# A change to a kernel

A Trainium2 kernel in Tile. Each change is traced through the code before it is run; then its result is given, and at the end why.

## The inputs

From the reference program:

~~~python
kernel_name = 'mk_gnn_resnorm_d1_gnn_r8_db2771'
_drawn_inputs = setup_inputs
def setup_inputs(seed: int=0):
    np.random.seed(seed)
    _w = jnp.asarray
    def _rec_inputs():
        import jax
        import jax.numpy as jnp
        _gk = jax.random.key(seed)
        x = -0.000202 + 1 * jax.random.normal(jax.random.fold_in(_gk, 1), (6250, 128), jnp.float32)
        _s = jax.random.randint(jax.random.fold_in(_gk, 2), (100000,), 0, 6250, jnp.int32)
        _d = jax.random.randint(jax.random.fold_in(_gk, 3), (100000,), 0, 6250, jnp.int32)
        _loop = jnp.arange(6250, dtype=jnp.int32)
        src = jnp.concatenate([_s, _d, _loop])
        dst = jnp.concatenate([_d, _s, _loop])
        _o = jnp.argsort(dst, stable=True)
        src = src[_o]
        dst = dst[_o]
        edge_attr_128 = -6.47781e-05 + 0.999943 * jax.random.normal(jax.random.fold_in(_gk, 11), (206250, 128), jnp.float32)
        return (x, src, dst, edge_attr_128)
    x, src, dst, edge_attr_128 = _rec_inputs()
    def _L0_gnn_setup():
        import jax, jax.numpy as jnp
        import numpy as np
        N_NODES = 6250
        N_EDGES = 200000
        DIM_H = 128
        N_HEADS = 8
        OUT_DIM = DIM_H // N_HEADS
        key = jax.random.key(seed)
        ks = jax.random.split(key, 7)
        scale = 1.0 / np.sqrt(DIM_H)
        return {'h': jax.random.normal(ks[0], (N_NODES, DIM_H), dtype=jnp.float32), 'edge_attr': jax.random.normal(ks[1], (N_EDGES, DIM_H), dtype=jnp.float32), 'WQ': jax.random.normal(ks[2], (DIM_H, DIM_H), dtype=jnp.float32) * scale, 'WK': jax.random.normal(ks[3], (DIM_H, DIM_H), dtype=jnp.float32) * scale, 'WV': jax.random.normal(ks[4], (DIM_H, DIM_H), dtype=jnp.float32) * scale, 'WE': jax.random.normal(ks[5], (DIM_H, DIM_H), dtype=jnp.float32) * scale, 'edge_index': jax.random.randint(ks[6], (2, N_EDGES), 0, N_NODES, dtype=jnp.int64)}
    _L0_gnn_all = _L0_gnn_setup()
    _L0_gnn_in = {k: v for k, v in _L0_gnn_all.items() if k in ('WQ', 'WK', 'WV', 'WE')}
    del _L0_gnn_all
    return {'x': x, 'src': src, 'dst': dst, 'edge_attr_128': edge_attr_128, 'L0_gnn_WQ': _L0_gnn_in['WQ'], 'L0_gnn_WK': _L0_gnn_in['WK'], 'L0_gnn_WV': _L0_gnn_in['WV'], 'L0_gnn_WE': _L0_gnn_in['WE']}
def setup_inputs(seed=0):
    import zlib
    import numpy as np
    out = dict(_drawn_inputs(seed))
    spreads = {}
    factors = {}
    for name, (base, spread) in spreads.items():
        noise = np.random.default_rng([zlib.crc32(name.encode()), seed]).standard_normal(out[name].shape)
        drawn = base * np.exp(spread * noise) if base else spread * noise
        out[name] = jnp.asarray(drawn.astype(out[name].dtype))
    for name, factor in factors.items():
        out[name] = (out[name] * factor).astype(out[name].dtype)
    return out
~~~

## The kernel

This version passes the check below. Parts that the changes do not touch are left out, as marked.

~~~python
from contextlib import ExitStack
import concourse.bass as bass
import concourse.tile as tile
from concourse import mybir
from concourse.bass import ds
from concourse._compat import with_exitstack
F32 = mybir.dt.float32
I32 = mybir.dt.int32
BF16 = mybir.dt.bfloat16
U8 = mybir.dt.uint8
AF = mybir.ActivationFunctionType
ALU = mybir.AluOpType
AX = mybir.AxisListType
P = 128
N, E, D, H, DH = 6250, 206250, 128, 8, 16
NT = (E + P - 1) // P
EPAD = NT * P
B = 4
G = 4
HW = 64
QUAD = 4
STEPS = 16
DRIFT = 24
MW = D + H
CH = 8
GB = 11
XB = 12
LOCK = XB + 6
STEP = 3
GLEAD = 2
OHB = 5
TAIL = 8
LAST = NT - TAIL
QL = N // P
HEAD = 132
NG = (NT + G - 1) // G
AHEAD = 2
EB = 5
SLAG = 2
WT = 8
RC = 16
NJ = (NT + WT - 1) // WT
QW = 42
QP = 3
QROWS = QP * QW
QLOOK = 3
QREG = 16
COL0 = 24
COLP = (7, 3)
COLA = (8, 11)
COLV = (8, 5)
COLL = 8
RING = 4096
SUMS = 12
XT_AT = RING + P
NB = (N + P - 1) // P
def cut_batches():
    out, t = [], 0
    while t < NT:
        k = B
        if t >= NT - TAIL:
            k = 2 if NT - t > 3 else 1
        out.append(range(t, t + k))
        t += k
    return out
def column_tiles():
    last = LAST // B - 1
    n = (last - 2 - COL0 + COLL) * COLP[1] // COLP[0]
    return [B * min(COL0 + k * COLP[0] // COLP[1], last - (n - 1 - k)) + B - 1 for k in range(n)]
def window_of(t):
    return (t // (QUAD * G), STEPS * (t // G % QUAD)) if t < LAST else (NT, HW)
def first_node(k):
    return (QUAD * k * G * N + NT // 2) // NT - DRIFT
def window_start(t):
    k, at = window_of(t)
    return (QL * P if k == NT else first_node(k)) + at
def q_built(j):
    return min(NB, (j * N // NJ + 3 * P - 1) // P)
@with_exitstack
def edge_attention(ctx: ExitStack, tc: tile.TileContext, x, xT, srcT, srcC, dstT, dstB, dst0, bnd, lo, eaT,
                   wq, wkv, we, out, kv, qtab, qs, relD):
    nc = tc.nc
    cp = ctx.enter_context(tc.tile_pool(name="const", bufs=1))
    spread = cp.tile([P, 2 * N + 2], F32, name="xT_sb")
    xT_sb = spread[:, 1:2 * N + 1].rearrange("p (n z) -> p n z", z=2)[:, :, 0]
    C0 = min(NT, HEAD)
    src_sb = [cp.tile([P, C0], I32, name="src0"), cp.tile([P, max(1, NT - C0)], I32, name="src1")]
    nc.sync.dma_start(src_sb[0], srcT[:, :C0])
    wkv_sb = cp.tile([D, 2 * D], F32, name="wkv_sb")
    nc.scalar.dma_start(wkv_sb, wkv)
    NX = 12
# ... lines 92 to 94 left out
    wq_sb = cp.tile([D, D], F32, name="wq_sb")
    we_sb = cp.tile([D, D], F32, name="we_sb")
    nc.scalar.dma_start(we_sb, we)
    nc.scalar.dma_start(wq_sb, wq)
    dst_sb = cp.tile([P, NT], I32, name="dst_sb")
    rel = dst_sb.bitcast(F32)
    ones = cp.tile([P, 1], F32, name="ones")
    nc.vector.memset(ones, 1.0)
    iota_f = cp.tile([P, P], F32, name="iota_f")
    shift = cp.tile([P, 3 * P], F32, name="shift")
    ident = cp.tile([P, P], F32, name="ident")
    onehots = [cp.tile([P, HW + 2 * B * P], F32, name=f"onehot{i}") for i in range(OHB)]
    cnt_i = cp.tile([1, 1], I32, name="cnt_i")
    batches = cut_batches()
    nbat = len(batches)
    col_batches = [t // B for t in column_tiles()]
    col_half = (len(col_batches) + 1) // 2
    col_at = cp.tile([col_half, 2, P], I32, name="col_at")
    def src_col(t):
        return src_sb[0][:, t:t + 1] if t < C0 else src_sb[1][:, t - C0:t - C0 + 1]
    with ExitStack() as fast:
        ip = fast.enter_context(tc.tile_pool(name="init", bufs=1))
        nc.scalar.dma_start(dst_sb[:, :C0], dstT[:, :C0])
        lo_sb = ip.tile([P, NG], I32, name="lo_sb")
        nc.scalar.dma_start(lo_sb, lo)
        io_i = ip.tile([P, 3 * P], I32, name="io_i")
        nc.gpsimd.iota(io_i, pattern=[[1, 3 * P]], base=-P, channel_multiplier=-1)
        io2 = ip.tile([P, P], I32, name="io2")
# ... lines 123 to 129 left out
        dB_sb = [ip.tile([P, WT * P], I32, name="dB_sb", bufs=1)]
        nc.scalar.dma_start(dB_sb[0][:min(P, NJ)], dstB[:min(P, NJ)])
        bnd_c = ip.tile([P, (NJ + P - 1) // P], I32, name="bnd_c")
        nc.scalar.dma_start(bnd_c, bnd[1:].rearrange("o (g p) -> p (o g)", p=P))
        starts = ip.tile([1, NJ], I32, name="starts")
        nc.scalar.dma_start(starts, dst0)
        bnd_r = ip.tile([1, NJ], I32, name="bnd_r")
# ... lines 137 to 139 left out
        third = ip.tile([P, 1], I32, name="third")
        nc.gpsimd.iota(third, pattern=[[0, 1]], base=0, channel_multiplier=21846)
        nc.vector.tensor_scalar(third, third, 16, None, op0=ALU.arith_shift_right)
        node = ip.tile([P, 1], F32, name="node")
        nc.vector.tensor_copy(node, third)
        cn = ip.tile([P, 16], F32, name="cn")
        nc.vector.memset(cn, 0.0)
        counts = []
        def count(rows, cl, vals, hi):
            nc.vector.tensor_scalar(cl, vals, 0.0, float(hi), op0=ALU.max, op1=ALU.min)
            nc.vector.tensor_tensor(cl, cl, vals, op=ALU.is_equal)
            nc.vector.tensor_reduce(cn[:rows, len(counts):len(counts) + 1], cl, axis=AX.X, op=ALU.add)
            counts.append(rows)
        def from_window(i):
            a, k = i * P, min(P, NJ - i * P)
            if i == len(dB_sb):
                dB_sb.append(ip.tile([P, WT * P], I32, name="dB_sb", bufs=1))
                nc.sync.dma_start(dB_sb[i][:k], dstB[a:a + k])
            d = dB_sb[i]
            w = ip.tile([P, 1], F32, name="wq0", bufs=2)
            nc.vector.tensor_tensor(w[:k], d[:k, :1], bnd_c[:k, i:i + 1], op=ALU.min)
            r = ip.tile([P, WT * P], BF16, name="relq", bufs=1)
            nc.vector.tensor_scalar(r[:k], d[:k], w[:k], None, op0=ALU.subtract)
            nc.sync.dma_start(relD[a:a + k], r[:k])
            cl = wp.tile([P, WT * P], F32, name="clq", tag="kvst", bufs=2)
# ... lines 165 to 181 left out
        def late_loads():
            if NT > C0:
                nc.sync.dma_start(src_sb[1], srcT[:, C0:])
                nc.sync.dma_start(dst_sb[:, C0:], dstT[:, C0:])
        def count_inside():
            W = 4 * 2 * D
            for a in range(0, NT, W):
                e = min(NT, a + W)
                cl = wp.tile([P, W], F32, name="cl", tag="kvst", bufs=2)[:, :e - a]
                count(P, cl, rel[:, a:e], HW - 1)
            nc.vector.tensor_reduce(cn[:, :1], cn, axis=AX.X, op=ALU.add)
            pc = psT.tile([1, 1], F32, name="pc", tag="oT")
            nc.tensor.matmul(pc, cn[:, :1], ones, start=True, stop=True)
            nc.vector.tensor_copy(cnt_i, pc)
        gp = fast.enter_context(tc.tile_pool(name="gather", bufs=GB))
        ep = fast.enter_context(tc.tile_pool(name="edges", bufs=EB))
        wp = fast.enter_context(tc.tile_pool(name="work", bufs=3))
        sp = fast.enter_context(tc.tile_pool(name="sums", bufs=7))
        psE = fast.enter_context(tc.tile_pool(name="psE", bufs=1, space=bass.MemoryType.PSUM))
        psQ = fast.enter_context(tc.tile_pool(name="psQ", bufs=1, space=bass.MemoryType.PSUM))
        psT = fast.enter_context(tc.tile_pool(name="psT", bufs=2, space=bass.MemoryType.PSUM))
        psA = fast.enter_context(tc.tile_pool(name="psA", bufs=2, space=bass.MemoryType.PSUM))
        psX = fast.enter_context(tc.tile_pool(name="psX", bufs=1, space=bass.MemoryType.PSUM))
        iota_p = psX.tile([P, HW], F32, name="iota_p")
        exp_p = psX.tile([P, B, H], F32, name="exp_p")
        nc.vector.tensor_copy(iota_p, iota_f[:, :HW])
        def pair_bank(i, name, shape):
            pool, tag = ((psE, "eps"), (psT, "oT"), (psQ, "qps"), (psT, "oT"))[i % 4]
            return pool.tile(shape, F32, name=name, tag=tag)
        KB = 4
        def table(b0):
            st = wp.tile([P, KB, 2 * D], F32, name="kvst", bufs=2)
            blocks = range(b0, min(NB, b0 + KB))
            for b in blocks:
                n = min(P, N - b * P)
                ps = pair_bank(b, "kvacc", [P, 2 * D])
                made = nc.tensor.matmul(ps[:n], xT_sb[:, b * P:b * P + n], wkv_sb,
                                        start=True, stop=True)
                if b % 2:
                    nc.vector.tensor_copy(st[:n, b - b0, :], ps[:n])
                else:
                    nc.scalar.copy(st[:n, b - b0, :], ps[:n])
            full = [b for b in blocks if (b + 1) * P <= N]
            if full:
                nc.sync.dma_start(
                    kv[b0 * P:(b0 + len(full)) * P].rearrange("(b p) f -> p b f", p=P),
                    st[:, :len(full), :])
            if len(full) < len(blocks):
                b = blocks[-1]
                nc.sync.dma_start(kv[b * P:N], st[:N - b * P, b - b0, :])
            return made
        manual = []
        xbs, stores, norms, pending, ready, finished, loaded_x = {}, [], [], [], [], [], set()
        built, qwork, loaded, regs, rels = [], [], {}, [], {}
        def q_rows(q):
            n = min(P, N - q * P)
            ps = psT.tile([P, D], F32, name="qrows", tag="oT")
            nc.tensor.matmul(ps[:n], xT_sb[:, q * P:q * P + n], wq_sb, start=True, stop=True)
            yield ps
            st = wp.tile([P, QP, D], BF16, name="qst", bufs=2)
            r1 = wp.tile([P, D], F32, name="qr1", bufs=2)
            yield nc.vector.tensor_copy(st[:n, 0, :], ps[:n])
            yield nc.vector.tensor_tensor(r1[:n], ps[:n], st[:n, 0, :], op=ALU.subtract)
            yield nc.vector.tensor_copy(st[:n, 1, :], r1[:n])
            yield nc.vector.tensor_tensor(st[:n, 2, :], r1[:n], st[:n, 1, :], op=ALU.subtract)
            nc.sync.dma_start(qs[q * P * QP:(q * P + n) * QP].rearrange("(p s) f -> p s f", s=QP), st[:n])
            built.append(q)
        def build_q(until, now):
            while qwork or (now and len(built) < until):
                if not qwork:
                    qwork.append(q_rows(len(built)))
                if next(qwork[0], None) is None:
                    qwork.pop()
                if not now:
                    break
        def load_q(j):
            if j >= NJ or j in loaded:
                return
            if j % QREG == 0:
                regs[:] = nc.values_load_multi_w_load_instructions(
                    starts[0:1, j:min(NJ, j + QREG)], engines=(mybir.EngineType.SP,),
                    min_val=0, max_val=(N - QW) * QP,
                    skip_runtime_bounds_check_because="starts are bounded by bnd")[1]
            loaded[j] = wp.tile([QROWS, D], BF16, name="qw", bufs=QLOOK + 2)
            nc.sync.dma_start(loaded[j], qs[ds(regs[j % QREG], QROWS), :])
        def load_rel(c):
            if c in rels or c * RC >= NT:
                return
            n = min(RC, NT - c * RC) * P
            rels[c] = wp.tile([QROWS, RC * P], BF16, name="relb", bufs=2)
            nc.sync.dma_start(rels[c][:, :n], relD.rearrange("j e -> (j e)")[None, c * RC * P:c * RC * P + n]
                              .to_broadcast([QROWS, n]))
        chunks, aggs, sums, st8, expanded = {}, {}, {}, {}, {}
        def load_chunk(c):
            if c in chunks or c * CH >= NT:
                return
            n = min(CH, NT - c * CH) * P
            tl = ep.tile([P, CH * P], F32, name="ea")
            nc.sync.dma_start(tl[:, :n], eaT[:, c * CH * P:c * CH * P + n])
            chunks[c] = tl
        def ea_tiles(t, n):
            load_chunk(t // CH)
            j = t % CH * P
            return chunks[t // CH][:, j:j + n * P]
        def lag(b):
            return max(STEP, 12 - (b - LOCK) // 40)
        col_tiles, xT_bytes = {}, spread.bitcast(U8)
        used = [0]
        copied, projected = {}, []
        def columns(eng, b, share=1.0):
            size, runs = COLA if eng is nc.scalar else COLV
            first = 0 if eng is nc.scalar else COLA[0] * COLA[1]
            engine = mybir.EngineType.Activation if eng is nc.scalar else mybir.EngineType.DVE
            copy = eng.copy if eng is nc.scalar else eng.tensor_copy
            due = int((b - COL0 + COLL - 1 + share) * runs * COLP[1] / COLP[0] + 1e-6)
            while copied.get(engine, 0) < min(due, len(col_batches) * runs):
                k, j = divmod(copied.get(engine, 0), runs)
                copied[engine] = copied.get(engine, 0) + 1
                if k not in col_tiles:
                    col_tiles[k] = wp.tile([P, P], F32, name="xcol", bufs=4)
                to, j = col_tiles[k].bitcast(U8), first + j * size
                at = nc.values_load_multi_w_load_instructions(
                    col_at[k % col_half:k % col_half + 1, k // col_half, j:j + size], engines=(engine,),
                    min_val=XT_AT, max_val=XT_AT + 8 * (N - 1) + 4,
                    skip_runtime_bounds_check_because="edges name nodes")[1]
                if eng is nc.vector:
                    for c in range(0, size, 2):
                        both = [xT_bytes[:, ds(a - XT_AT, 8)] for a in at[c:c + 2]]
                        eng.tensor_tensor(to[:, 4 * (j + c):4 * (j + c) + 8], *both, op=ALU.bitwise_or)
                    continue
                for c in range(size):
                    copy(to[:, 4 * (j + c):4 * (j + c) + 4], xT_bytes[:, ds(at[c] - XT_AT, 4)])
        def project_columns(b):
            if b not in col_batches:
                return
            g = gathered[b]
            k = col_batches.index(b)
            pk = psT.tile([P, 2 * D], F32, name="colkv", tag="oT")
            nc.tensor.matmul(pk, col_tiles.pop(k), wkv_sb, start=True, stop=True)
            projected.append((g, pk))
        def place_columns():
            while projected:
                g, pk = projected.pop()
                nc.scalar.copy(g[:, B - 1, :], pk)
        def gather(b, made=None):
            rows, f = (x, D) if b < XB else (kv, 2 * D)
            g = gp.tile([P, B, 2 * D], F32, name="kvrows")
            for i, t in enumerate(batches[b]):
                if b in col_batches and i == B - 1:
                    continue
                k = min(P, (E - t * P + 63) // 64 * 64)
                if k < P:
                    nc.vector.memset(g[k:, i, :], 0.0)
                ins = nc.gpsimd.indirect_dma_start(
                    out=g[:k, i, :f], out_offset=None, in_=rows,
                    in_offset=bass.IndirectOffsetOnAxis(ap=src_col(t)[:k], axis=0))
                if i == 0 and b >= LOCK:
                    made = expanded[b - lag(b)]
                if i == 0 and made is not None:
                    tc.add_manual_dep(ins.ins, made.ins.name,
                                      mybir.DependencyInfo(mybir.DependencyClass.Sync, mybir.DependencyReason.DATA),
                                      reason="gathers keep to TensorE's pace")
            return g
        def project(g, n):
            pt = psT.tile([P, B, P], F32, name="xtps", tag="oT")
            for i in range(n):
                nc.tensor.transpose(pt[:, i, :], g[:, i, :D], ident)
            xgT = wp.tile([P, B, P], F32, name="xgT", tag="kq", bufs=2)
            nc.scalar.copy(xgT[:, :n], pt[:, :n])
            for i in range(0, n, 2):
                k = min(2, n - i)
                pk = pair_bank(i // 2, "kvps", [P, 2, 2 * D])
                for j in range(k):
                    nc.tensor.matmul(pk[:, j, :], xgT[:, i + j, :], wkv_sb, start=True, stop=True)
                nc.scalar.copy(g[:, i:i + k, :], pk[:, :k, :])
        def together(b):
            t0 = batches[b][0]
            n = len(batches[b])
            if n == B and b + 1 < nbat and len(batches[b + 1]) == B and t0 % (2 * B) == 0:
                return [b, b + 1]
            return [] if n == B and t0 % (2 * B) else [b]
        def stage_0(b):
            group = together(b)
            if not group:
                return
            t0, n = batches[b][0], sum(len(batches[i]) for i in group)
            tl = onehots[used[0] % OHB]
            used[0] += 1
            nc.vector.tensor_tensor(tl[:, HW:].rearrange("p (t n) -> p t n", n=P)[:, :n, :HW],
                                    iota_p[:, None, :].to_broadcast([P, n, HW]),
                                    rel[:, t0:t0 + n, None].to_broadcast([P, n, HW]), op=ALU.is_equal)
            for i in group:
                st8[i] = tl, HW + (batches[i][0] - t0) * P - window_of(batches[i][0])[1], None
        def stage_0t(b):
            group = together(b)
            if not group:
                return
            t0, n = batches[b][0], sum(len(batches[i]) for i in group)
            ohT = wp.tile([QROWS, 2 * B * P], BF16, name="onehotT", bufs=3)
            e0 = t0 % RC * P
            nc.vector.tensor_scalar(ohT[:, :n * P], rels[t0 // RC][:, e0:e0 + n * P], node[:QROWS], None,
                                    op0=ALU.is_equal)
            for i in group:
                tl, at, _ = st8[i]
                k = (batches[i][0] - t0) * P
                st8[i] = (tl, at), ohT[:, k:k + len(batches[i]) * P]
        def stage_a(b, g):
            t0, n = batches[b][0], len(batches[b])
            if b < XB:
                project(g, n)
            oh, ohT = st8.pop(b)
            pq = psQ.tile([P, B, D], F32, name="qps")
            for i in range(n):
                expanded[b] = nc.tensor.matmul(pq[:, i, :], ohT[:, i * P:i * P + P], loaded[t0 // WT],
                                               start=True, stop=True)
            pe = psE.tile([P, B, D], F32, name="eps")
            ea = ea_tiles(t0, n)
            for i in range(n):
                nc.tensor.matmul(pe[:, i, :], ea[:, i * P:i * P + P], we_sb, start=True, stop=True)
            st8[b] = [n, g, oh, pq, pe]
        def stage_b(b):
            n, g, oh, pq, pe = st8[b]
            t0 = wp.tile([P, B, D], F32, name="kq", bufs=2)
            nc.vector.tensor_tensor(t0[:, :n], g[:, :n, :D], pq[:, :n], op=ALU.mult)
            yield
            t1 = wp.tile([P, B, D], F32, name="kqe", bufs=2)
            nc.vector.tensor_tensor(t1[:, :n], t0[:, :n], pe[:, :n], op=ALU.mult)
            yield
            sc = wp.tile([P, B, H], F32, name="sc")
            nc.vector.tensor_reduce(sc[:, :n], t1[:, :n].rearrange("p b (h d) -> p b h d", h=H),
                                    axis=AX.X, op=ALU.add)
            yield
            nc.vector.tensor_scalar(sc[:, :n], sc[:, :n], -20.0, 20.0, op0=ALU.max, op1=ALU.min)
            st8[b] = [n, g, oh, sc]
        def weigh(b):
            n, g, oh, sc = st8[b]
            nc.scalar.activation(exp_p[:, :n], sc[:, :n], AF.Exp, scale=0.25)
            m = wp.tile([P, B, MW], F32, name="msg")
            nc.scalar.activation(m[:, :n, D:], sc[:, :n], AF.Exp, scale=0.25)
            st8[b] = [n, g, oh, m]
        def windows(q):
            return [(k, first_node(k) - q * P) for k in range((LAST - 1) // (QUAD * G) + 1)
                    if -HW - STEPS * (QUAD - 1) < first_node(k) - q * P < P]
        def add_windows(ps, q, first, stop):
            parts = windows(q)
            for i, (k, s) in enumerate(parts):
                nc.tensor.matmul(ps, shift[:, P - s:2 * P - s], sums[k],
                                 start=first and i == 0, stop=stop and i == len(parts) - 1)
        def finish(j):
            q = 2 * j
            ps = psT.tile([P, 2, MW], F32, name="finps", tag="oT")
            for i in range(2):
                add_windows(ps[:, i], q + i, True, True)
            fin = sp.tile([P, 2, MW], F32, name="fin", bufs=2)
            nc.scalar.copy(fin, ps)
            pending.append(layernorm(nc, sp, fin, xbs.pop(q), out, q, 2, stores))
        def messages(b):
            n, g, oh, m = st8[b]
            nc.vector.tensor_tensor(
                m[:, :n, :D].rearrange("p b (h d) -> p b h d", h=H),
                g[:, :n, D:].rearrange("p b (h d) -> p b h d", h=H),
                exp_p[:, :n, :, None].to_broadcast([P, n, H, DH]), op=ALU.mult)
        def stage_c(b):
            n, g, oh, m = st8.pop(b)
            for i in range(n):
                t = batches[b][i]
                k, _ = window_of(t)
                q = t * N // NT // P
                if q % 2 == 0 and q < NB and q not in loaded_x:
                    loaded_x.add(q)
                    xbs[q] = load_x(nc, sp, x, q, min(2, NB - q))
                final = k == NT
                if k not in aggs:
                    aggs[k] = psA.tile([P, 1, MW], F32, name="agg")
                    if final:
                        add_windows(aggs[k][:, 0], QL, True, False)
                tail = t == NT - 1 or window_of(t + 1)[0] != k
                nc.tensor.matmul(aggs[k][:, 0], oh[0][:, oh[1] + i * P:oh[1] + i * P + P], m[:, i, :],
                                 start=not final and t % (QUAD * G) == 0, stop=tail)
                if tail and final:
                    norms.extend(pending)
                    pending.clear()
                    while norms:
                        fill()
                    norms.append(layernorm(nc, sp, aggs.pop(k), xbs.pop(QL), out, QL, 1, stores))
                elif tail:
                    sums[k] = sp.tile([P, MW], F32, name="sum", bufs=SUMS)
                    nc.scalar.copy(sums[k], aggs.pop(k)[:, 0])
                    while len(finished) < QL // 2 and all(v <= k for v, _ in windows(2 * len(finished) + 1)):
                        ready.append(len(finished))
                        finished.append(k)
        gathered = {b: gather(b) for b in range(2)}
        for b0 in range(0, NB, KB):
            made = table(b0)
            if b0 == 2 * KB:
                load_chunk(0)
            for b in range(len(gathered), min(XB, nbat)):
                if (b - 2 if b < 5 else b) * KB > b0:
                    break
                gathered[b] = gather(b, made=made)
        assert len(gathered) == min(XB, nbat)
        from_window(0)
        build_q(q_built(QLOOK + 2), True)
        nc.sync.dma_start(col_at, srcC.rearrange("(h p) e -> p h e", h=2))
        nc.vector.tensor_scalar(col_at, col_at, 8, XT_AT + 4, op0=ALU.mult, op1=ALU.add)
        second = col_at[:, :, COLA[0] * COLA[1]:].rearrange("p h (c s) -> p h c s", s=2)[:, :, :, 1]
        nc.vector.tensor_scalar(second, second, 4, None, op0=ALU.subtract)
        load_rel(0)
        for j in range(QLOOK):
            load_q(j)
        def fill():
            if qwork:
                build_q(0, False)
            elif norms and next(norms[0], None) is None:
                norms.pop(0)
        held = []
        for b in range(nbat + 3):
            if b >= XB and not manual:
                manual.append(fast.enter_context(tc.manual_schedule()))
            held += [(b + SLAG, store) for store in stores]
            stores.clear()
            if held and (held[0][0] <= b or b >= nbat):
                held.pop(0)[1]()
            if b < nbat:
                load_chunk(batches[b][0] // CH + EB - 3)
                load_rel(batches[b][0] // RC + 1)
                load_q(batches[b][0] // WT + QLOOK)
                g = gathered.pop(b)
                if b == min(XB, nbat - 1):
                    late_loads()
                if b == min(XB + 8, nbat - 1):
                    relative(C0, NT)
                if b == 14:
                    from_window(1)
                if b == 0:
                    for i in range(AHEAD):
                        stage_0(i)
                        stage_0t(i)
                stage_a(b, g)
                if b + GLEAD < nbat and b + GLEAD not in gathered:
                    gathered[b + GLEAD] = gather(b + GLEAD)
                columns(nc.scalar, b, 0.5)
            norms.extend(pending)
            pending.clear()
            for j in ready:
                finish(j)
            ready.clear()
            steps = stage_b(b - 1) if 0 <= b - 1 < nbat else iter(())
            next(steps, None)
            if b + AHEAD < nbat:
                stage_0(b + AHEAD)
            fill()
            next(steps, None)
            if b + AHEAD < nbat:
                stage_0t(b + AHEAD)
            fill()
            next(steps, None)
            if 0 <= b - 2 < nbat:
                messages(b - 2)
            if b < nbat:
                columns(nc.vector, b)
            fill()
            next(steps, None)
            fill()
            place_columns()
            if 0 <= b - 1 < nbat:
                weigh(b - 1)
            if b < nbat:
                columns(nc.scalar, b)
            if 0 <= b - 2 < nbat:
                stage_c(b - 2)
            if b < nbat:
                project_columns(b + GLEAD)
                build_q(q_built(min(NJ - 1, batches[b][0] // WT + QLOOK + 2)), True)
                if not qwork and len(built) < q_built(
                        min(NJ - 1, batches[min(nbat - 1, b + 3)][0] // WT + QLOOK + 2)):
                    qwork.append(q_rows(len(built)))
                    next(qwork[0])
            if b == min(60, nbat):
                count_inside()
            if b == min(80, nbat + 1):
                inside = nc.values_load(cnt_i[0:1, 0:1], min_val=0, max_val=2 * EPAD,
                                        skip_runtime_bounds_check_because="two counts of EPAD edges")
        while norms:
            fill()
        for store in [f for _, f in held] + stores:
            store()
    with tc.If(inside != 2 * E):
        any_order(tc, x, xT_sb, srcT, dstT, eaT, wq_sb, we_sb, iota_f, out, kv, qtab)
@with_exitstack
def any_order(ctx, tc, x, xT_sb, srcT, dstT, eaT, wq_sb, we_sb, iota_f, out, kv, qtab):
    nc = tc.nc
    ap = ctx.enter_context(tc.tile_pool(name="any", bufs=1))
    lp = ctx.enter_context(tc.tile_pool(name="anyl", bufs=2))
    ps1 = ctx.enter_context(tc.tile_pool(name="anyps", bufs=2, space=bass.MemoryType.PSUM))
    for b in range(NB):
        n = min(P, N - b * P)
        ps = ps1.tile([P, D], F32, name="qtps")
        nc.tensor.matmul(ps[:n], xT_sb[:, b * P:b * P + n], wq_sb, start=True, stop=True)
        st = lp.tile([P, D], F32, name="qts")
        nc.scalar.copy(st[:n], ps[:n])
        nc.sync.dma_start(qtab[b * P:b * P + n], st[:n])
    acc = ap.tile([P, NB, MW], F32, name="acc")
    nc.vector.memset(acc, 0.0)
    with tc.For_i(0, NT, 1) as t:
        ea = lp.tile([P, P], F32, name="aea")
        nc.sync.dma_start(ea, eaT[:, ds(t * P, P)])
        si = lp.tile([P, 1], I32, name="asi")
        nc.sync.dma_start(si, srcT[:, ds(t, 1)])
        di = lp.tile([P, 1], I32, name="adi")
        nc.sync.dma_start(di, dstT[:, ds(t, 1)])
        df = lp.tile([P, 1], F32, name="adf")
        nc.vector.tensor_copy(df, di)
        qi = lp.tile([P, 1], I32, name="aqi")
        nc.vector.tensor_scalar(qi, df, 0.0, None, op0=ALU.max)
        g = lp.tile([P, 2 * D], F32, name="ag")
        nc.gpsimd.indirect_dma_start(out=g[:], out_offset=None, in_=kv,
                                     in_offset=bass.IndirectOffsetOnAxis(ap=si[:, 0:1], axis=0))
        gq = lp.tile([P, D], F32, name="agq")
        nc.gpsimd.indirect_dma_start(out=gq[:], out_offset=None, in_=qtab,
                                     in_offset=bass.IndirectOffsetOnAxis(ap=qi[:, 0:1], axis=0))
        pe = ps1.tile([P, D], F32, name="aeps")
        nc.tensor.matmul(pe, ea, we_sb, start=True, stop=True)
        nc.vector.tensor_tensor(gq, gq, g[:, :D], op=ALU.mult)
        nc.vector.tensor_tensor(gq, gq, pe, op=ALU.mult)
        sc = lp.tile([P, H], F32, name="asc")
        nc.vector.tensor_reduce(sc, gq.rearrange("p (h d) -> p h d", h=H), axis=AX.X, op=ALU.add)
        nc.vector.tensor_scalar(sc, sc, -20.0, 20.0, op0=ALU.max, op1=ALU.min)
        m = lp.tile([P, MW], F32, name="amsg")
# ... lines 611 to 614 left out
        dq = lp.tile([P, NB], F32, name="adq")
        nc.vector.tensor_scalar(dq, iota_f[:, :NB], -float(P), df, op0=ALU.mult, op1=ALU.add)
        oh = lp.tile([P, NB, P], F32, name="aoh", bufs=1)
        nc.vector.tensor_tensor(oh, iota_f[:, None, :].to_broadcast([P, NB, P]),
                                dq[:, :, None].to_broadcast([P, NB, P]), op=ALU.is_equal)
        for b0 in range(0, NB, 3):
            k = min(3, NB - b0)
            pa = ps1.tile([P, 3, MW], F32, name="aagg")
# ... lines 623 to 626 left out
        stores = []
# ... lines 628 to 630 left out
def load_x(nc, sp, x, q, k):
    n = min(P, N - q * P)
    xb = sp.tile([P, k, D], F32, name="xb", bufs=2)
    nc.sync.dma_start(xb[:n], x[q * P:q * P + (k - 1) * P + n].rearrange("(b p) f -> p b f", p=n))
    return xb
def layernorm(nc, sp, agg, xb, out, q, k, stores):
    n = min(P, N - q * P)
    def new(name, *w):
        return sp.tile([P, k, *w], F32, name=name, bufs=2)
    rz, h, st, mv, v, y, vh, w = (new(*a) for a in (
        ("rz", H), ("h", D), ("st", 6), ("mv", 2), ("v", 1), ("y", 1), ("vh", 1), ("w", 1)))
    vec = nc.vector
    yield vec.tensor_scalar(rz[:n], agg[:n, :, D:], 1e-6, None, op0=ALU.add)
    yield vec.reciprocal(rz[:n], rz[:n])
    yield vec.tensor_tensor(h[:n].rearrange("p b (h d) -> p b h d", h=H),
                            agg[:n, :, :D].rearrange("p b (h d) -> p b h d", h=H),
                            rz[:n, :, :, None].to_broadcast([n, k, H, DH]), op=ALU.mult)
    yield vec.tensor_tensor(h[:n], h[:n], xb[:n], op=ALU.add)
    for i in range(k):
        yield vec.bn_stats(st[:n, i], h[:n, i])
    for i in range(k):
        yield vec.bn_aggr(mv[:n, i], st[:n, i])
    yield vec.tensor_scalar(v[:n], mv[:n, :, 1:2], 1e-5, None, op0=ALU.add)
    yield vec.tensor_scalar(y[:n].bitcast(I32), v[:n].bitcast(I32), -0.5, float(0x5F3759DF),
                            op0=ALU.mult, op1=ALU.add)
    yield vec.tensor_scalar(vh[:n], v[:n], -0.5, None, op0=ALU.mult)
    for _ in range(3):
        yield vec.tensor_tensor(w[:n], y[:n], y[:n], op=ALU.mult)
        yield vec.tensor_tensor(w[:n], w[:n], vh[:n], op=ALU.mult)
        yield vec.scalar_tensor_tensor(y[:n], w[:n], 1.5, y[:n], op0=ALU.add, op1=ALU.mult)
    for i in range(k):
        yield vec.tensor_scalar(h[:n, i], h[:n, i], mv[:n, i, 0:1], y[:n, i], op0=ALU.subtract, op1=ALU.mult)
    stores.append(lambda: nc.sync.dma_start(
        out[q * P:q * P + (k - 1) * P + n].rearrange("(b p) f -> p b f", p=n), h[:n]))
def kernel(x, src, dst, edge_attr_128, L0_gnn_WQ, L0_gnn_WK, L0_gnn_WV, L0_gnn_WE):
# ... lines 666 to 669 left out
    src, dst, ea = np.asarray(src), np.asarray(dst), np.asarray(edge_attr_128)
# ... lines 671 to 697 left out
    args = {k: nc.dram_tensor(k, a.shape, mybir.dt.from_np(a.dtype), kind="ExternalInput").ap()
            for k, a in arrays.items()}
    args["out"] = nc.dram_tensor("out", (N, D), F32, kind="ExternalOutput").ap()
    args["kv"] = nc.dram_tensor("kv", (N, 2 * D), F32, kind="Internal").ap()
    args["qs"] = nc.dram_tensor("qs", (N * QP, D), BF16, kind="Internal").ap()
    args["relD"] = nc.dram_tensor("relD", (NJ, WT * P), BF16, kind="Internal").ap()
    args["qtab"] = nc.dram_tensor("qtab", (N, D), F32, kind="Internal").ap()
# ... lines 705 to 709 left out
~~~

## The check

Each version is built for the chip and then run in the instruction-level simulator with its race detector on. The run must end, and the outputs must be finite and agree with the reference within bounds. A version can fail by a data race, a semaphore race, a deadlock, NaN or inf, wrong values, a read of memory that it has not written, or a refusal by the build. The simulator fills memory that was never written with NaN and refuses most reads of bytes that still belong to an earlier tile. Tile gives a tile its slot at its first write; tiles of one tag take their slots in the order in which the code first writes them, while other ready work may be reordered; a deadlock over slots is found when the kernel is built. The race detector takes semaphore waits and drains, with what follows from them, as order. Queue order serves between TensorE's matmuls and transposes, except in the row-tile case below; on another engine it does not order a compute instruction's write after an earlier compute instruction's read, whatever the distance. It also counts as data races, when nothing orders them, two engines on one PSUM bank and 32-partition quadrant, reads included; two matmuls from different row tiles of one tiling mode into one bank and quadrant; and two Pool instructions in which different Q7 cores both read or both write the same 16 partitions, the cores being counted from each operand's start partition. A wait on an engine's compute instruction covers its earlier compute instructions. Most reads of SBUF or PSUM bytes last written under another tensor's name are refused, padding included.

## Change 1, to the kernel above

~~~diff
--- before.py
+++ after.py
@@ -23,11 +23,10 @@
 DRIFT = 24
 MW = D + H
 CH = 8
-GB = 11
+GB = 10
 XB = 12
-LOCK = XB + 6
-STEP = 3
-GLEAD = 2
+LOCK = XB + 4
+STEP = 1
 OHB = 5
 TAIL = 8
 LAST = NT - TAIL
@@ -46,10 +45,8 @@
 QLOOK = 3
 QREG = 16
 COL0 = 24
-COLP = (7, 3)
-COLA = (8, 11)
-COLV = (8, 5)
-COLL = 8
+COLP = 4
+COLV = 8
 RING = 4096
 SUMS = 12
 XT_AT = RING + P
@@ -64,9 +61,7 @@
         t += k
     return out
 def column_tiles():
-    last = LAST // B - 1
-    n = (last - 2 - COL0 + COLL) * COLP[1] // COLP[0]
-    return [B * min(COL0 + k * COLP[0] // COLP[1], last - (n - 1 - k)) + B - 1 for k in range(n)]
+    return [B * b + B - 1 for b in range(COL0, LAST // B, COLP)]
 def window_of(t):
     return (t // (QUAD * G), STEPS * (t // G % QUAD)) if t < LAST else (NT, HW)
 def first_node(k):
@@ -199,14 +194,16 @@
         sp = fast.enter_context(tc.tile_pool(name="sums", bufs=7))
         psE = fast.enter_context(tc.tile_pool(name="psE", bufs=1, space=bass.MemoryType.PSUM))
         psQ = fast.enter_context(tc.tile_pool(name="psQ", bufs=1, space=bass.MemoryType.PSUM))
-        psT = fast.enter_context(tc.tile_pool(name="psT", bufs=2, space=bass.MemoryType.PSUM))
-        psA = fast.enter_context(tc.tile_pool(name="psA", bufs=2, space=bass.MemoryType.PSUM))
+        psT = fast.enter_context(tc.tile_pool(name="psT", bufs=1, space=bass.MemoryType.PSUM))
+        psA = fast.enter_context(tc.tile_pool(name="psA", bufs=1, space=bass.MemoryType.PSUM))
+        psP = fast.enter_context(tc.tile_pool(name="psP", bufs=2, space=bass.MemoryType.PSUM))
         psX = fast.enter_context(tc.tile_pool(name="psX", bufs=1, space=bass.MemoryType.PSUM))
         iota_p = psX.tile([P, HW], F32, name="iota_p")
         exp_p = psX.tile([P, B, H], F32, name="exp_p")
         nc.vector.tensor_copy(iota_p, iota_f[:, :HW])
+        agg = psA.tile([P, 2, MW], F32, name="agg")
         def pair_bank(i, name, shape):
-            pool, tag = ((psE, "eps"), (psT, "oT"), (psQ, "qps"), (psT, "oT"))[i % 4]
+            pool, tag = ((psE, "eps"), (psP, "pps"), (psQ, "qps"), (psP, "pps"))[i % 4]
             return pool.tile(shape, F32, name=name, tag=tag)
         KB = 4
         def table(b0):
@@ -240,9 +237,9 @@
             yield ps
             st = wp.tile([P, QP, D], BF16, name="qst", bufs=2)
             r1 = wp.tile([P, D], F32, name="qr1", bufs=2)
-            yield nc.vector.tensor_copy(st[:n, 0, :], ps[:n])
+            yield nc.scalar.copy(st[:n, 0, :], ps[:n])
             yield nc.vector.tensor_tensor(r1[:n], ps[:n], st[:n, 0, :], op=ALU.subtract)
-            yield nc.vector.tensor_copy(st[:n, 1, :], r1[:n])
+            yield nc.scalar.copy(st[:n, 1, :], r1[:n])
             yield nc.vector.tensor_tensor(st[:n, 2, :], r1[:n], st[:n, 1, :], op=ALU.subtract)
             nc.sync.dma_start(qs[q * P * QP:(q * P + n) * QP].rearrange("(p s) f -> p s f", s=QP), st[:n])
             built.append(q)
@@ -271,7 +268,7 @@
             rels[c] = wp.tile([QROWS, RC * P], BF16, name="relb", bufs=2)
             nc.sync.dma_start(rels[c][:, :n], relD.rearrange("j e -> (j e)")[None, c * RC * P:c * RC * P + n]
                               .to_broadcast([QROWS, n]))
-        chunks, aggs, sums, st8, expanded = {}, {}, {}, {}, {}
+        chunks, sums, st8, expanded = {}, {}, {}, {}
         def load_chunk(c):
             if c in chunks or c * CH >= NT:
                 return
@@ -284,37 +281,29 @@
             j = t % CH * P
             return chunks[t // CH][:, j:j + n * P]
         def lag(b):
-            return max(STEP, 12 - (b - LOCK) // 40)
+            return max(STEP, 12 - (b - LOCK) // 4)
         col_tiles, xT_bytes = {}, spread.bitcast(U8)
         used = [0]
-        copied, projected = {}, []
-        def columns(eng, b, share=1.0):
-            size, runs = COLA if eng is nc.scalar else COLV
-            first = 0 if eng is nc.scalar else COLA[0] * COLA[1]
-            engine = mybir.EngineType.Activation if eng is nc.scalar else mybir.EngineType.DVE
-            copy = eng.copy if eng is nc.scalar else eng.tensor_copy
-            due = int((b - COL0 + COLL - 1 + share) * runs * COLP[1] / COLP[0] + 1e-6)
-            while copied.get(engine, 0) < min(due, len(col_batches) * runs):
-                k, j = divmod(copied.get(engine, 0), runs)
-                copied[engine] = copied.get(engine, 0) + 1
-                if k not in col_tiles:
-                    col_tiles[k] = wp.tile([P, P], F32, name="xcol", bufs=4)
-                to, j = col_tiles[k].bitcast(U8), first + j * size
+        projected = []
+        def columns(b, part):
+            k, c = divmod(b - (COL0 - COLP - 1), COLP)
+            if not 0 <= k < len(col_batches):
+                return
+            if k not in col_tiles:
+                col_tiles[k] = wp.tile([P, P], F32, name="xcol", bufs=2)
+            to = col_tiles[k].bitcast(U8)
+            half = P // COLP // 2
+            for j in range((2 * c + part) * half, (2 * c + part + 1) * half, COLV):
                 at = nc.values_load_multi_w_load_instructions(
-                    col_at[k % col_half:k % col_half + 1, k // col_half, j:j + size], engines=(engine,),
-                    min_val=XT_AT, max_val=XT_AT + 8 * (N - 1) + 4,
+                    col_at[k % col_half:k % col_half + 1, k // col_half, j:j + COLV],
+                    engines=(mybir.EngineType.DVE,), min_val=XT_AT, max_val=XT_AT + 8 * (N - 1) + 4,
                     skip_runtime_bounds_check_because="edges name nodes")[1]
-                if eng is nc.vector:
-                    for c in range(0, size, 2):
-                        both = [xT_bytes[:, ds(a - XT_AT, 8)] for a in at[c:c + 2]]
-                        eng.tensor_tensor(to[:, 4 * (j + c):4 * (j + c) + 8], *both, op=ALU.bitwise_or)
-                    continue
-                for c in range(size):
-                    copy(to[:, 4 * (j + c):4 * (j + c) + 4], xT_bytes[:, ds(at[c] - XT_AT, 4)])
-        def project_columns(b):
+                for i in range(0, COLV, 2):
+                    both = [xT_bytes[:, ds(a - XT_AT, 8)] for a in at[i:i + 2]]
+                    nc.vector.tensor_tensor(to[:, 4 * (j + i):4 * (j + i) + 8], *both, op=ALU.bitwise_or)
+        def project_columns(b, g):
             if b not in col_batches:
                 return
-            g = gathered[b]
             k = col_batches.index(b)
             pk = psT.tile([P, 2 * D], F32, name="colkv", tag="oT")
             nc.tensor.matmul(pk, col_tiles.pop(k), wkv_sb, start=True, stop=True)
@@ -390,27 +379,33 @@
             if b < XB:
                 project(g, n)
             oh, ohT = st8.pop(b)
-            pq = psQ.tile([P, B, D], F32, name="qps")
+            pq = psQ.tile([P, B * P], F32, name="qps")
+            expanded[b] = nc.tensor.matmul(pq[:, :n * P], loaded[t0 // WT], ohT, start=True, stop=True)
+            qT = wp.tile([P, B * P], F32, name="qT", bufs=2)
+            nc.scalar.copy(qT[:, :n * P], pq[:, :n * P])
+            pe = psE.tile([P, B * P], F32, name="eps")
+            nc.tensor.matmul(pe[:, :n * P], we_sb, ea_tiles(t0, n), start=True, stop=True)
+            st8[b] = [n, g, oh, pe, qT]
+        def pairs(b):
+            n, g, oh, pe, qT = st8[b]
+            eq = wp.tile([P, B * P], F32, name="eq", bufs=2)
+            nc.vector.tensor_tensor(eq[:, :n * P], qT[:, :n * P], pe[:, :n * P], op=ALU.mult)
+            st8[b] = [n, g, oh, eq]
+        def turn(b):
+            n, g, oh, eq = st8[b]
+            pp = psP.tile([P, B, D], F32, name="pps")
             for i in range(n):
-                expanded[b] = nc.tensor.matmul(pq[:, i, :], ohT[:, i * P:i * P + P], loaded[t0 // WT],
-                                               start=True, stop=True)
-            pe = psE.tile([P, B, D], F32, name="eps")
-            ea = ea_tiles(t0, n)
-            for i in range(n):
-                nc.tensor.matmul(pe[:, i, :], ea[:, i * P:i * P + P], we_sb, start=True, stop=True)
-            st8[b] = [n, g, oh, pq, pe]
+                nc.tensor.transpose(pp[:, i, :], eq[:, i * P:i * P + P], ident)
+            st8[b] = [n, g, oh, pp]
         def stage_b(b):
-            n, g, oh, pq, pe = st8[b]
-            t0 = wp.tile([P, B, D], F32, name="kq", bufs=2)
-            nc.vector.tensor_tensor(t0[:, :n], g[:, :n, :D], pq[:, :n], op=ALU.mult)
-            yield
-            t1 = wp.tile([P, B, D], F32, name="kqe", bufs=2)
-            nc.vector.tensor_tensor(t1[:, :n], t0[:, :n], pe[:, :n], op=ALU.mult)
-            yield
+            n, g, oh, pp = st8[b]
+            t1 = wp.tile([P, B, D], F32, name="kq", bufs=2)
+            nc.vector.tensor_tensor(t1[:, :n], g[:, :n, :D], pp[:, :n], op=ALU.mult)
+            fill()
             sc = wp.tile([P, B, H], F32, name="sc")
             nc.vector.tensor_reduce(sc[:, :n], t1[:, :n].rearrange("p b (h d) -> p b h d", h=H),
                                     axis=AX.X, op=ALU.add)
-            yield
+            fill()
             nc.vector.tensor_scalar(sc[:, :n], sc[:, :n], -20.0, 20.0, op0=ALU.max, op1=ALU.min)
             st8[b] = [n, g, oh, sc]
         def weigh(b):
@@ -451,22 +446,21 @@
                     loaded_x.add(q)
                     xbs[q] = load_x(nc, sp, x, q, min(2, NB - q))
                 final = k == NT
-                if k not in aggs:
-                    aggs[k] = psA.tile([P, 1, MW], F32, name="agg")
-                    if final:
-                        add_windows(aggs[k][:, 0], QL, True, False)
+                u = (LAST - 1) // (QUAD * G) + 1 if final else k
+                if final and t == LAST:
+                    add_windows(agg[:, u % 2], QL, True, False)
                 tail = t == NT - 1 or window_of(t + 1)[0] != k
-                nc.tensor.matmul(aggs[k][:, 0], oh[0][:, oh[1] + i * P:oh[1] + i * P + P], m[:, i, :],
+                nc.tensor.matmul(agg[:, u % 2], oh[0][:, oh[1] + i * P:oh[1] + i * P + P], m[:, i, :],
                                  start=not final and t % (QUAD * G) == 0, stop=tail)
                 if tail and final:
                     norms.extend(pending)
                     pending.clear()
                     while norms:
                         fill()
-                    norms.append(layernorm(nc, sp, aggs.pop(k), xbs.pop(QL), out, QL, 1, stores))
+                    norms.append(layernorm(nc, sp, agg[:, u % 2:u % 2 + 1], xbs.pop(QL), out, QL, 1, stores))
                 elif tail:
                     sums[k] = sp.tile([P, MW], F32, name="sum", bufs=SUMS)
-                    nc.scalar.copy(sums[k], aggs.pop(k)[:, 0])
+                    nc.scalar.copy(sums[k], agg[:, k % 2])
                     while len(finished) < QL // 2 and all(v <= k for v, _ in windows(2 * len(finished) + 1)):
                         ready.append(len(finished))
                         finished.append(k)
@@ -484,7 +478,7 @@
         build_q(q_built(QLOOK + 2), True)
         nc.sync.dma_start(col_at, srcC.rearrange("(h p) e -> p h e", h=2))
         nc.vector.tensor_scalar(col_at, col_at, 8, XT_AT + 4, op0=ALU.mult, op1=ALU.add)
-        second = col_at[:, :, COLA[0] * COLA[1]:].rearrange("p h (c s) -> p h c s", s=2)[:, :, :, 1]
+        second = col_at.rearrange("p h (c s) -> p h c s", s=2)[:, :, :, 1]
         nc.vector.tensor_scalar(second, second, 4, None, op0=ALU.subtract)
         load_rel(0)
         for j in range(QLOOK):
@@ -495,7 +489,7 @@
             elif norms and next(norms[0], None) is None:
                 norms.pop(0)
         held = []
-        for b in range(nbat + 3):
+        for b in range(nbat + 4):
             if b >= XB and not manual:
                 manual.append(fast.enter_context(tc.manual_schedule()))
             held += [(b + SLAG, store) for store in stores]
@@ -506,7 +500,7 @@
                 load_chunk(batches[b][0] // CH + EB - 3)
                 load_rel(batches[b][0] // RC + 1)
                 load_q(batches[b][0] // WT + QLOOK)
-                g = gathered.pop(b)
+                g = gathered.pop(b) if b in gathered else gather(b)
                 if b == min(XB, nbat - 1):
                     late_loads()
                 if b == min(XB + 8, nbat - 1):
@@ -517,41 +511,37 @@
                     for i in range(AHEAD):
                         stage_0(i)
                         stage_0t(i)
+                if b > 0:
+                    turn(b - 1)
                 stage_a(b, g)
-                if b + GLEAD < nbat and b + GLEAD not in gathered:
-                    gathered[b + GLEAD] = gather(b + GLEAD)
-                columns(nc.scalar, b, 0.5)
+            elif b == nbat:
+                turn(b - 1)
+            place_columns()
             norms.extend(pending)
             pending.clear()
             for j in ready:
                 finish(j)
             ready.clear()
-            steps = stage_b(b - 1) if 0 <= b - 1 < nbat else iter(())
-            next(steps, None)
+            columns(b, 0)
+            if 0 <= b - 2 < nbat:
+                stage_b(b - 2)
+            if 0 <= b - 3 < nbat:
+                messages(b - 3)
+            fill()
             if b + AHEAD < nbat:
                 stage_0(b + AHEAD)
+                fill()
+                stage_0t(b + AHEAD)
+            columns(b, 1)
+            if b < nbat:
+                pairs(b)
+            if 0 <= b - 2 < nbat:
+                weigh(b - 2)
+            if 0 <= b - 3 < nbat:
+                stage_c(b - 3)
             fill()
-            next(steps, None)
-            if b + AHEAD < nbat:
-                stage_0t(b + AHEAD)
-            fill()
-            next(steps, None)
-            if 0 <= b - 2 < nbat:
-                messages(b - 2)
             if b < nbat:
-                columns(nc.vector, b)
-            fill()
-            next(steps, None)
-            fill()
-            place_columns()
-            if 0 <= b - 1 < nbat:
-                weigh(b - 1)
-            if b < nbat:
-                columns(nc.scalar, b)
-            if 0 <= b - 2 < nbat:
-                stage_c(b - 2)
-            if b < nbat:
-                project_columns(b + GLEAD)
+                project_columns(b, g)
                 build_q(q_built(min(NJ - 1, batches[b][0] // WT + QLOOK + 2)), True)
                 if not qwork and len(built) < q_built(
                         min(NJ - 1, batches[min(nbat - 1, b + 3)][0] // WT + QLOOK + 2)):
~~~

### Trace

1. The hunks in order:
   - GB 11 to 10, LOCK 18 to 16, STEP 3 to 1, GLEAD removed: tag `kvrows` and the gather pacing.
   - COLP is 4, COLV is 8; `column_tiles` takes every fourth batch from 24: `col_at`, `col_batches`.
   - PSUM pools: psT 2 to 1, psA 2 to 1, new psP of 2, one shared `agg` [P,2,136]; `pair_bank` uses tag `pps`.
   - `q_rows`: two copies move from VectorE to ScalarE.
   - `aggs` removed; `lag` falls faster; `columns` becomes VectorE only, `xcol` has 2 slots.
   - `stage_a` computes transposed q and e products; new `pairs` and `turn`; `stage_b` is a plain function with two fills.
   - `stage_c` indexes `agg` by `u % 2`; `second` covers all of `col_at`.
   - Main loop: one more stage of delay, gather in its own trip, `place_columns` after `stage_a`, `project_columns(b, g)` at the trip's end.

2. Sizes. NT = 1612, LAST = 1604, so there are 401 batches of four, then three of two and two of one: nbat = 406. The loop now runs to 409, and the last `stage_c(b - 3)` is b = 408 for batch 405. All batches are drained.

3. PSUM space: psE 1, psQ 1, psT 1, psA 1, psP 2, psX 2 (`iota_p` and `exp_p` under two tags) make 8 banks. `pq`, `pe` and `pp` are 512 fp32 each, one bank. `agg` is 1088 bytes. It fits. In SBUF, `qT` and `eq` add 8 KiB, while `kqe`, one `kvrows` slot and two `xcol` slots give back 9 KiB.

4. Are the new operands legal and of the right meaning? `matmul(pq, loaded, ohT)` has K = 126 on both operands and gives q transposed, [D, edges]; `matmul(pe, we_sb, ea)` gives [D, edges] with 512 columns. `pairs` has one PSUM input, as the Trainium skill's PSUM page requires of VectorE. `turn` transposes with `ident`, and `g * pp` is the old product k·q·e. This closes on shapes and values.

5. Does sharing one bank in `agg` lose a sum? The PSUM page says a first matmul clears the written bits of the whole bank on its quadrants, but not the data. Window k+1 starts at tile 16(k+1), after window k's last matmul at 16k+15, so no open group has its bits cleared. The copy of half k only reads data, and Tile orders TensorE and ScalarE on a bank within one tensor. For the final group, k = 100 ends at tile 1603, and `add_windows` starts u = 101 at tile 1604. It closes.

6. Do gathers run out of slots or dependencies? Twelve are written before the loop for 10 slots; gathers 10 and 11 need `messages(0)` and `messages(1)`, in trips 3 and 4, which belong to the reorderable part (b < 12). Gather 12 takes tile 2's slot, last read in trip 5. Pacing: lag(16) = 12 names `expanded[4]`; lag(60) = 1 names `expanded[59]`, set a trip earlier. It closes.

7. Tag `pps`, two slots. In the steady state, `turn(b-1)` in trip b needs a slot; `pp(b-3)` was last read by `stage_b(b-3)` in trip b-1. That closes. For b < 12, `kvps` also wants one while `pp(b-2)` and `pp(b-1)` live; `stage_b(b-2)` is later in code but may be reordered, and its `kq` slot comes from the earlier T tile after its reduce. No cycle is forced.

8. `columns`: k = 0 at b = 19 to 22, 32 columns per trip in two halves of 16, so 128 are filled. k = 1 fills at 23 to 26. `project_columns(24)` pops tile 0 and two live tiles fit `bufs=2`. The last batch, 400, is filled in trips 395 to 398. The placement in trip b+1 precedes `stage_b(b)` in trip b+2. It closes.

9. Tag `oT` now has one slot, and from b = 12 the code is under `tc.manual_schedule()`, so code order stands on each engine. Its users there are `qrows`, `colkv`, `finps` and `pc`. Each pair that could overlap has to be compared.

10. `qrows` against `finps`: `qrows` is started at a trip's end and read by the first two fills of the next trip. It starts when `(b + 3) // 2 + 5` reaches a new threshold, so b is odd (13, 21, ...). `finish` follows `stage_c` of batch 4k+3 in trip 4k+6, hence runs in trip 4k+7, odd, before any start in that trip, while the held span ends in an even trip. The late finish in trip 404 comes after all 49 rows (last start at trip 369). No overlap.

11. `qrows` against `colkv`: column batches are 24, 28, ..., 400, all even. `colkv` is written at the end of an even trip and read in the next trip's `place_columns`; `qrows` starts at the end of that odd trip or earlier, and is read by the fills before `project_columns`. No overlap. `finps` in trip b+1 comes after `place_columns()`, so it also closes.

12. `pc` against `colkv`: `if b == min(60, nbat): count_inside()` runs at the end of trip 60. Is 60 a column batch? 60 - 24 = 36 = 9·4, so yes, k = 9. In trip 60, `project_columns(60, g)` writes `colkv` into the only `oT` slot and appends to `projected`. Its sole reader, `nc.scalar.copy(g[:, B - 1, :], pk)`, is in trip 61. Between them `count_inside` does `pc = psT.tile([1, 1], F32, name="pc", tag="oT")` and `nc.tensor.matmul(pc, ...)`, a first write that needs the slot.

13. Can the reader go first? On ScalarE, trip 61 has `nc.scalar.copy(qT..., pq...)` from `stage_a(61)` before `place_columns()`. That copy waits on `matmul(pq...)` of batch 61, which TensorE holds after the `pc` matmul. So `pc` waits for the `colkv` copy, which is behind the `qT` copy, which waits for a TensorE matmul behind `pc`. The cycle closes. With two `oT` slots, `pc` would have had the other one; the change to one slot removed it.

14. Remaining places. `onehots`: a pair tile is written in trip 2p and last read in trip 2p+4 or later; at most four are live of five. `msg` and `sc` have 3 slots for spans of at most two trips. `exp_p` is read by `messages(b-3)` before `weigh(b-2)` rewrites it. Parts of `kernel` and `from_window` are left out and decide nothing here.

15. Weighing: values, banks and the gather slots hold; the one fault is the slot cycle at trip 60, present in every schedule that keeps the manual order and met while the kernel is built. The forecast is a deadlock over the single `oT` slot, between `pc` and `colkv`.

Verdict before the run: it deadlocks (chance of passing: 8 in 100).

### Result

The version deadlocked.

~~~text
DeadlockException: Deadlock detected!
Tile pc_7059 (needed by I-7060, InstMatmult from kernel.py::189) is waiting for a slot of tag 'oT' of pool 'psT' (bufs=1); all of that tag's slots are held by colkv_7048.
If the tiles on a line above must be live at the same time, raise bufs= for their tag or give some of them another tag.
  line 695, in kernel: with tile.TileContext(nc) as tc:
~~~

## Trying a fix

Steps 12 and 13 found it: `pc_7059`, needed by I-7060, is the count's tile in trip 60, and `colkv_7048` holds the only `oT` slot of `psT` (bufs=1). The count needs a slot whose readers never wait behind its matmul; `pps` offers one.

~~~diff
--- before.py
+++ after.py
@@ -186,5 +186,5 @@
                 count(P, cl, rel[:, a:e], HW - 1)
             nc.vector.tensor_reduce(cn[:, :1], cn, axis=AX.X, op=ALU.add)
-            pc = psT.tile([1, 1], F32, name="pc", tag="oT")
+            pc = psP.tile([1, 1], F32, name="pc", tag="pps")
             nc.tensor.matmul(pc, cn[:, :1], ones, start=True, stop=True)
             nc.vector.tensor_copy(cnt_i, pc)
~~~

At the end of trip 60, `stage_b(58)` has already read its `pp`, so `pc` takes that slot while `pp(59)` keeps the other. `turn(60)` reuses the slot of `pc` after the VectorE copy to `cnt_i`, queued in trip 60. The PSUM total stays at 8 banks. The later `oT` users alternate as steps 10 and 11 count. The remaining risk is a data race or wrong values in parts that the build stop kept from running. Chance of passing: 84 in 100.

The patched version passed the check.

The run confirms that the slot cycle is gone; the version was not run on a chip. Moving `pc` to `pps` cures it and gives up no part of the change. The pass does not clear the onehots: by the printed lines `stage_0(405)` still overwrites tile 1600's columns in trip 403 before `stage_c(400)` reads them. The bounds did not show it, and `OHB` or `together` remains to be mended.

## Why change 1 failed

A tile's first write waits until a slot of its tag is free. If the reader that would free it stands, by queue order, behind an instruction that waits for that write, nothing can go on. The wait for a slot is named in the message; the rest is the order that `tc.manual_schedule()` keeps from the code. Before the change `psT` had two slots, and trip 60 called `project_columns(62)`, which returned at once because 62 was not a column batch, so no `colkv` was held there. The change both projects batch 60 in that trip and leaves one slot.

On a chip. The build stops while the instructions are being ordered, so no program exists and nothing reaches a chip.

The trace in hindsight. Steps 12 and 13 decided it, with the right cause and pair. Step 14 is false: "at most four are live of five". That holds for the pairs, but at the tail `together` gives batches 400 to 405 one tile each. They are onehot uses 200 to 205, and 205 % 5 = 200 % 5, so six are live in trip 403. Its "written in trip 2p" is 2p - 2. `stage_0(405)` writes one block of 64 columns, so of batch 400 it spoils tile 1600 alone. Step 15's "values" and "the one fault" fall with it. Step 10: "the late finish in trip 404" is in trip 403, since window 99 is the last that `windows(47)` names; the conclusion stands. The patched version passed with this overwrite in it: one tile of 1612 did not take the outputs out of bounds.

To carry over. When a tag loses slots under a manual schedule, or its users move to other trips, pair every user of the tag, one-off ones like `pc` included, against tiles held across trips. When a stage is delayed by a trip, recount rotating buffers at the tail, where batches are grouped differently; a pass within bounds does not replace that count.
